# A change to a kernel

A Trainium2 kernel in raw Bass. Each change is traced through the code before it is run; then its result is given, and at the end why.

## The inputs

From the reference program:

~~~python
kernel_name = 'mk_perceiver_d1_seqx_r8_7da994'
~~~

The reference program's inputs, by name, type and shape:

~~~text
x: float32 [64, 32, 256]
ctx_512: float32 [64, 257, 64]
L0_xattn_Wq: float32 [2048, 256]
L0_xattn_w_kc_q: float32 [16, 128, 192]
L0_xattn_w_kc_kv: float32 [16, 128, 64]
L0_xattn_W_qr: float32 [16, 192, 64]
L0_xattn_W_kr: float32 [16, 64, 64]
L0_xattn_Wo: float32 [256, 2048]
L0_attn_q_w: float32 [2048, 256]
L0_attn_kr_w: float32 [256, 256]
L0_attn_down_w: float32 [256, 256]
L0_attn_upk_w: float32 [256, 256]
L0_attn_upv_w: float32 [512, 256]
L0_attn_o_w: float32 [256, 2048]
L0_ffn_w_gate: float32 [1024, 256]
L0_ffn_w_up: float32 [1024, 256]
L0_ffn_w_down: float32 [256, 1024]
~~~

## The kernel

This version passes the check below. Parts that the changes do not touch are left out, as marked.

~~~python
from contextlib import ExitStack
import concourse.bass as bass
from concourse import mybir
F32 = mybir.dt.float32
I32 = mybir.dt.int32
F32R = mybir.dt.float32r
ALU = mybir.AluOpType
ACT = mybir.ActivationFunctionType
AX = mybir.AxisListType
P = 128
D = 256
KD = D // P
NTOK = 64 * 32
NT = NTOK // P
BT = P // 32
EPS = 1e-5
NEWTON = 3
LN_STEPS = 4 + 2 * NEWTON
XP = 8
CH = 3
L = 257
LC = L // P
SG = 8
LAG = 6
SC_PAIRS = 16
SU = 4
HC = 8
FT = 256
NF = NTOK // FT
def at_least(eng, sem, value):
    if not isinstance(value, int) or value > 0:
        eng.wait_ge(sem, value)
def is_tile(t, n):
    return isinstance(t, int) and t == n
def wait_alone(eng, sem, value, tick):
    eng.wait_ge(sem, value)
    eng.sem_inc(tick, 1)
def perceiver(nc, a, out):
    ctx = ExitStack()
    with ctx:
        WORDS, ARENA = 53200, 37840
        W0, W1, U0 = 9840, 18032, 34672
        regions = {}
        for start, end in ((0, W0), (W0, W1), (W1, U0), (U0, ARENA), (ARENA, WORDS)):
            with nc.sbuf_tensor(f"rounded{start}", [P, end - start], F32R) as t:
                regions[start, F32R] = end, t
            regions[start, F32] = end, ctx.enter_context(nc.sbuf_tensor(f"words{start}", [P, end - start], F32))
        ps = ctx.enter_context(nc.psum_tensor("ps", [P, 8, 512], F32))
        def shaped(v, shape):
            if len(shape) == 2:
                v = v.rearrange("p (a b) -> p a b", a=shape[0])
            if len(shape) == 3:
                v = v.rearrange("p (a b c) -> p a b c", a=shape[0], b=shape[1])
            if len(shape) == 4:
                v = v.rearrange("p (a b c d) -> p a b c d", a=shape[0], b=shape[1], c=shape[2])
            return v
        top = [0]
        def count(shape):
            n = 1
            for w in shape:
                n *= w
            return n
        def place(start, *shape, kind=F32):
            for (first, k), (end, t) in regions.items():
                if k == kind and first <= start < end:
                    assert start + count(shape) <= end, (start, shape)
                    return shaped(t[:, start - first:start - first + count(shape)], shape)
        def rplace(start, *shape):
            return place(start, *shape, kind=F32R)
        def carve(*shape):
            start = top[0]
            top[0] += count(shape)
            assert top[0] <= ARENA, top[0]
            return place(start, *shape)
        ident = carve(P)
# ... lines 76 to 85 left out
        SCOS = carve(CH * P)
        SSIN = carve(CH * P)
        MASK = carve(32)
        EVEN = carve(2)
        wk0 = top[0] = W0
        WK = carve(KD, SU, P)
        wv0 = top[0]
        WV = carve(KD, 512)
        a0 = top[0]
        A = [rplace(a0, KD, XP, CH * P), rplace(ARENA, KD, XP, CH * P)]
        top[0] += KD * XP * CH * P
        o0 = top[0]
        SM = carve(XP, CH, P)
        W2 = carve(XP, D)
        XCOS = carve(CH, 32)
        XSIN = carve(CH, 32)
        KCOS = carve(2, L)
        NCOS = carve(LC, 2 * 64)
        SAME = carve(32)
        OWNP = carve(4)
        OWNB = carve(4)
# ... lines 107 to 115 left out
        rF0 = carve(2, HC * P)
        top[0] = o0
        WOS = carve(SC_PAIRS, D)
        s0 = top[0]
        top[0] = raw0
        RING = 3
        PAIR = 2 * D + CH * P + CH * P + P + 2 * 64 + 2 * D
        ring = carve(RING, PAIR)
        rdown = carve(KD, D)
        rupk = carve(KD, D)
        rupv = carve(KD, 512)
        rkrw = carve(KD, SG, 2 * 16)
        top[0] = raw0
        kraw = carve(2, 2, L)
        assert top[0] <= raw0 + PAIR
        at = carve(2, 2, L)
        nmax = carve(2, 2)
        rsum = carve(2, 2)
        rinv = carve(2, 2)
        aT = carve(2, 2, LC * P)
        gl = carve(D)
        rwide = carve(4, P)
        assert top[0] <= raw0 + 2 * PAIR
        top[0] = raw0 + 2 * PAIR
        nraw = carve(2, LC, 2 * 64)
        kvn = carve(BT, LC, 64)
        KT = place(ARENA + 6144, BT, L)
        xq = place(ARENA + 7184, 2, 2, 2 * BT, P)
        rsp = place(ARENA + 11280, 2, P)
        m1 = place(ARENA + 11536, 2, CH * FT)
        m2 = place(ARENA + 13072, CH * FT)
        kl = place(ARENA + 13840, P)
        klraw = place(ARENA + 13968, P)
        klcos = place(ARENA + 14096, P)
        klT = klraw
        WQS = place(a0, KD, SG, 2 * P)
        rq = place(s0, 2, 2, 4 * P)
        assert s0 + 8 * 2 * P <= raw0
        top[0] = raw0
        r1 = [carve(CH * 2 * P), carve(2 * 2 * P)]
        r2 = [carve(CH * 2 * P), carve(2 * 2 * P)]
        v = carve(2, 512)
        rk = carve(2, 2 * P)
        kz = carve(2, 2, 2, 2 * P)
        sm = carve(4, 2 * P)
        smax = carve(2, 8)
        ssum = carve(2, 8)
        srcp = carve(2, 8)
        top[0] = max(top[0], raw0 + 2 * PAIR + 2 * (LC + 2) * 128 + BT * (LC + 2) * 64 + 1072)
        ctxT = place(top[0], XP, P)
        ctxH = rplace(top[0], 2, 4, P)
        top[0] += XP * P
# ... lines 168 to 176 left out
        v = [v, carve(2, 512)]
        gs = place(top[0] - 2048, 4, 2 * D)
        GH = [rplace(hnT0 + NTOK // 2, HC * P), rplace(hnT0 + NTOK + NTOK // 2, HC * P),
              rplace(ARENA, HC * P), rplace(ARENA + NTOK, HC * P)]
        GL = [rplace(rf0, 2, HC * P), rplace(rf1, 2, HC * P)]
        WOH = [rplace(ARENA + 4096, SC_PAIRS, D), rplace(o0, SC_PAIRS, D)]
        WD = rplace(ARENA + 8192, 2, HC, D)
        rD = place(ARENA + 8192 + HC * D, HC, D)
        hF = rplace(ARENA + 12288, 2, KD, 2 * FT)
        hT = rplace(ARENA + 14336, 2, 2, FT)
        WQ = [rplace(ARENA, KD, SG, 2 * P), rplace(a0, KD, SG, 2 * P)]
        WKS = [rplace(ARENA + 12288, KD, SU, P), rplace(wk0, KD, SU, P)]
        WVS = [rplace(ARENA + 13312, KD, 512), rplace(wv0, KD, 512)]
        hU = [rplace(ARENA + 14336, 2, KD, FT), rplace(u0, 2, KD, FT)]
        def QB(c):
            return ps[:, c // 2, c % 2 * FT:c % 2 * FT + FT]
        def SC(t, p):
            late = is_tile(t, NT - 1) or is_tile(t, NT - 2)
            return ps[:, 0:2, 0:L] if late and p % 2 else ps[:, 2:4, 0:L]
        TR = ps[:, 4:6, 0:LC * P]
        LK = ps[:, 6, :]
        LKT = ps[:, 1, 0:64]
        AX_ = ps[:, 7, 256:256 + 32]
        QT = ps[:, 6, 0:FT]
        OPX = ps[:, 6, FT:FT + D]
        CX = ps[:, 7, 0:P]
        RB = ps[:, 7, P:2 * P]
        def LNT(bank):
            return ps[:, bank, 256:512].rearrange("p (k t) -> p k t", k=KD)
        SCS = ps[:, 2, 0:2 * P]
        QS = [ps[:, 0:2, :].rearrange("p a b -> p (a b)")[:, 0:CH * FT], ps[:, 3, :]]
        TRS = ps[:, 2, 2 * P:4 * P]
        AVS = ps[:, 4:6, 0:2 * P]
        AVP = AVS.rearrange("p h (k t) -> p h k t", k=4)
        def halves(c):
            return c.rearrange("p k (h t) -> p h k t", h=2)
        VPS = ps[:, 3, :]
        OPS = [ps[:, 7, 0:D], ps[:, 6, 0:D]]
        GU = ps[:, 0:2, :]
        def DN(odd):
            return ps[:, 2:4, 0:D] if odd else ps[:, 4:6, 0:D]
        def sem(name):
            return ctx.enter_context(nc.semaphore(name))
        ld_x = [sem("ld_x0"), sem("ld_x1")]
        ld_tab = sem("ld_tab")
        ld_w = [sem(f"ld_w{i}") for i in range(XP)]
        ld_v = sem("ld_v")
        ld_k = sem("ld_k")
# ... lines 225 to 237 left out
        h_hi = sem("h_hi")
        h_sum = sem("h_sum")
        fold_done = sem("fold_done")
        fold_evac = sem("fold_evac")
        fold_lo = sem("fold_lo")
        x_hi = sem("x_hi")
        x_lo = sem("x_lo")
        kz_roped = sem("kz_roped")
        kv_mul = sem("kv_mul")
        kv_roped = sem("kv_roped")
        qb_done = sem("qb_done")
        qb_first = sem("qb_first")
        rope_first = sem("rope_first")
        rope_mul = sem("rope_mul")
        rope_added = sem("rope_added")
        qt_done = sem("qt_done")
        q_ready = sem("q_ready")
        sc_done = sem("sc_done")
        mx_ready = sem("mx_ready")
        exp_done = sem("exp_done")
        ri_ready = sem("ri_ready")
        rwide_ready = sem("rwide_ready")
        rb_evac = sem("rb_evac")
        tr_done = sem("tr_done")
        tr_evac = sem("tr_evac")
        av_done = sem("av_done")
        cx_evac = sem("cx_evac")
        wo_hi = sem("wo_hi")
        wo_lo = sem("wo_lo")
        wd_hi = sem("wd_hi")
        wd_lo = sem("wd_lo")
        sctx_lo = sem("sctx_lo")
        w_hi = sem("w_hi")
        w_lo = sem("w_lo")
        u_hi = sem("u_hi")
        u_lo = sem("u_lo")
        sqk_done = sem("sqk_done")
        srope_mul = sem("srope_mul")
        srope_added = sem("srope_added")
        skeys_added = sem("skeys_added")
        keys_masked = sem("keys_masked")
        sscore_done = sem("sscore_done")
        smasked = sem("smasked")
        smax_ready = sem("smax_ready")
# ... lines 282 to 313 left out
        ax_ready = sem("ax_ready")
# ... lines 315 to 323 left out
        pool_tick = sem("pool_tick")
        glast = nc.dram_tensor("last_keys", (NT, 64, D), F32, kind="Internal").ap()
        block = ctx.enter_context(nc.Block())
        NFOLD = 4 * XP + 2 * KD
        FB = 4
        def fold_out(k, width):
            return ps[:, 2 + k % FB, 0:width]
        def raw(p):
            at, out = 0, []
            for n in (2 * D, CH * P, CH * P, P, 2 * 64, 2 * D):
                out.append(ring[:, p % RING, at:at + n])
                at += n
            return out
        def q_part(p, tp):
            j = (4 * (tp % 2) + (p - 1) // 2 + 7) % 8
            par = tp // 2 if tp % 2 == 0 and p == 1 else 1 - tp // 2
            return xq[:, par, j // 4, :, 32 * (j % 4):32 * (j % 4) + 32]
        def x_item(p):
            return 2 * (p // 4) + p % 2, p % 4 // 2
        def pre_units(step, first, end):
            for j in range(first, end):
                for i in range(2):
                    step(j // 4 - 2, 2 * (j % 4) + i, True, False, False, 2 + j // 4)
        def x_tiles(eng, step):
            for t in range(4):
                for p in range(XP):
                    step(t, p, True, True, t > 0, t, t // 2)
            for t in range(4, NT - 4):
                for p in range(XP):
                    step(t, p, True, True, True, t % 4, t // 2)
            for t in range(NT - 4, NT):
                for p in range(XP):
                    step(t, p, t < NT - 2, True, True, t % 4, t // 2)
        def s_tiles(eng, step):
            for r in range(2, 2 * SU):
                step(0, r, True, False, 0)
            for u in range(1, NF - 1):
                for r in range(2 * SU):
                    step(u, r, True, True, u % 2)
            for r in range(2 * SU):
                step(NF - 1, r, True, True, 1)
# ... lines 365 to 381 left out
        def item(r, lag):
            return (r - lag) % 8 // 2, (r - lag) % 2
        def alive(r, lag, cur, prev):
            return (r >= lag and cur) or (r < lag and prev)
        def w_raw(k):
            return (WK, WV)[k] if k < 2 else WQS[:, :, 2 * k - 4:2 * k - 2]
        def w_part(half, k):
            return (WKS, WVS)[k][half] if k < 2 else WQ[half][:, :, 2 * k - 4:2 * k - 2]
        @block.sync
        def _(sp):
            xt = a["x"].rearrange("b s d -> (b s) d").rearrange("(t p) d -> p t d", p=P)
            sp.dma_start(ring[:, 0], a["pairs"][0]).then_inc(ld_w[0], 16)
            sp.dma_start(ident, a["ident"]).then_inc(ld_x[0], 16)
            sp.dma_start(xres[:, 0:NT // 2], xt[:, 0:NT // 2]).then_inc(ld_x[0], 16)
            sp.dma_start(ring[:, 1], a["pairs"][1]).then_inc(ld_w[1], 16)
            sp.dma_start(xres[:, NT // 2:], xt[:, NT // 2:]).then_inc(ld_x[1], 16)
            sp.dma_start(klraw[0:64], a["kvn"][:, 0, LC]).then_inc(ld_l, 16)
            sp.dma_start(klcos[0:64], a["ncos"][0:1, LC].to_broadcast([64, P])).then_inc(ld_l, 16)
            sp.dma_start(XCOS, a["xcos"]).then_inc(ld_tab, 16)
            sp.dma_start(XSIN, a["xsin"]).then_inc(ld_tab, 16)
            sp.dma_start(KCOS, a["kcos"]).then_inc(ld_tab, 16)
            sp.dma_start(NCOS, a["ncos"][:, 0:LC]).then_inc(ld_tab, 16)
            for p in range(2, RING):
                sp.dma_start(ring[:, p], a["pairs"][p]).then_inc(ld_w[p], 16)
# ... lines 406 to 417 left out
            def save_last(k):
                sp.wait_ge(g_evac, k + 1)
                sp.dma_start(glast.rearrange("t (b e r) d -> e (t b) r d", b=BT, e=2)[:, :, 2 * k:2 * k + 2],
                             gs[:, k].rearrange("p (r d) -> p r d", r=2)).then_inc(g_saved, 16)
# ... lines 422 to 424 left out
            def load_keys(m, i):
                at_least(sp, kz_roped, m - 1)
                sp.dma_start(kraw[:, i], a["kvT"][m]).then_inc(ld_kr[i], 16)
            def load_rows(m, i):
                at_least(sp, kv_roped, m - 1)
                sp.dma_start(nraw[:, i], a["kvn"][m, :, 0:LC]).then_inc(ld_nr[i], 16)
            for m in range(2):
                load_keys(m, m)
                load_rows(m, m)
            def load_last(t):
                if t == 0:
                    sp.wait_ge(g_saved, 64)
                if t > 1:
                    sp.wait_ge(op_done, t - 1)
                sp.dma_start(gl[64 * (t % 2):64 * (t % 2) + 64], glast[t]).then_inc(ld_g[t % 2], 16)
# ... lines 440 to 473 left out
            def store(t, done):
                sp.wait_ge(fresid_done, done)
                sp.dma_start(ot[:, bass.ds(2 * t, 2)], xres[:, bass.ds(2 * t, 2)]).then_inc(ld_out, 16)
            with sp.Fori(0, NF) as t:
                store(t, 2 * t + 2)
            sp.wait_ge(ld_out, 16 * NF)
        @block.gpsimd
        def _(pool):
            def rope_transposed(i, loaded):
                pool.wait_ge(ld_kr[i], loaded)
                nc.gpsimd.tensor_tensor(kraw[:, i], kraw[:, i], KCOS, ALU.mult).then_inc(kv_mul, 1)
            def keys_sum(batch, slot):
                pool.wait_ge(kv_mul, batch + 1)
                nc.gpsimd.tensor_tensor(KT[:, slot], kraw[:, slot % 2, 0], kraw[:, slot % 2, 1],
                                        ALU.add).then_inc(kz_roped, 1)
            def rope_rows(slot, i, loaded, batch):
                pool.wait_ge(ld_nr[i], loaded)
                nc.gpsimd.tensor_tensor(nraw[:, i], nraw[:, i], NCOS, ALU.mult).then_inc(rows_mul, 1)
                pool.wait_ge(rows_mul, batch + 1)
                nc.gpsimd.tensor_tensor(kvn[:, slot], nraw[:, i, :, 0:64], nraw[:, i, :, 64:128],
                                        ALU.add).then_inc(kv_roped, 1)
            def split_x_lo(d, par):
                pool.wait_ge(x_hi, d + 1)
                nc.gpsimd.tensor_tensor(hU[par][:, 1], hnT[:, :, bass.ds(d * FT, FT)], hU[par][:, 0],
                                        ALU.subtract).then_inc(x_lo, 1)
            def split_lo(u, par):
                pool.wait_ge(u_hi, u + 1)
                nc.gpsimd.tensor_tensor(hU[par][:, 1], hnT[:, :, bass.ds(u * FT, FT)], hU[par][:, 0],
                                        ALU.subtract).then_inc(u_lo, 1)
            def step(t, p, has_q, has_a, has_prev, tp, d=0):
                n = 8 * t + p
                i = p % 2
                u = p // 2 % 2
                def add_products():
                    if has_q:
                        pool.wait_ge(rope_mul, n + 17)
                        cols = slice(FT, CH * FT) if i else slice(0, FT)
                        nc.gpsimd.tensor_tensor(m1[:, u, cols], m1[:, u, cols], m2[:, cols], ALU.add).then_inc(rope_added, 1)
                if is_tile(t, 0) and p == 0:
                    rope_transposed(0, 32)
                add_products()
                if has_a:
                    wait_alone(pool, ri_ready, n + 1, pool_tick)
                    nc.gpsimd.tensor_copy(rwide[:, p % 4].rearrange("p (e d) -> p e d", e=2),
                                          rinv[:, i].unsqueeze(2).to_broadcast([P, 2, 64])).then_inc(rwide_ready, 1)
                    b, half = x_item(p)
                    if p == 0 and has_prev:
                        pool.wait_ge(ax_ready, t)
                    nc.gpsimd.tensor_tensor(aw[:, 4 * b + half:4 * b + half + 3:2], at[:, i, :, L - 1], rinv[:, i],
                                            ALU.mult).then_inc(aw_ready, 1)
                if has_a and p == 7:
                    pool.wait_ge(aw_ready, n + 1)
                    nc.gpsimd.tensor_tensor(ax, aw.unsqueeze(2).to_broadcast([P, 4 * BT, 4]),
                                            OWNP.unsqueeze(1).to_broadcast([P, 4 * BT, 4]), ALU.mult).then_inc(ax_ready, 1)
                if has_a and p % 2 and not (is_tile(t, NT - 1) and p >= 3):
                    k = (p + 5) // 2
                    rope_transposed(k % 2, 32 * t + 16 * (k // 2 + 1))
                if has_a and p % 2 == 0 and not (is_tile(t, NT - 1) and p >= 4):
                    at_least(pool, sc_done, n - 1)
                    keys_sum(4 * t + p // 2 + 2, (p // 2 + 2) % 4)
                if has_a and p % 2 == 0 and (p or has_prev) and not (is_tile(t, NT - 1) and p == 6):
                    k = p // 2 + 1
                    if has_prev or p == 6:
                        pool.wait_ge(av_done, n - 3 if p % 4 else n - 4)
                    rope_rows(k % 4, k % 2, 32 * t + 16 * (k // 2 + 1), 4 * t + k)
                if has_a and tp % 2 and p == 5 and not is_tile(t, NT - 1) and not is_tile(t, NT - 3):
                    split_x_lo(d + 2, tp // 2)
                if is_tile(t, NT - 2) and p in (1, 5, 7):
# ... lines 542 to 545 left out
                    for k in {1: (0, 1), 5: (2, 3), 7: (4, 5)}[p]:
                        nc.gpsimd.tensor_copy(w_part(0, k), w_raw(k)).then_inc(w_hi, 1)
                if is_tile(t, NT - 1) and p == 6:
                    split_lo(0, 0)
            pool.wait_ge(ld_l, 32)
            nc.gpsimd.tensor_tensor(klraw[0:64], klraw[0:64], klcos[0:64], ALU.mult).then_inc(kl_mul, 1)
            pool.wait_ge(kl_mul, 1)
            for e in range(2):
                last = nc.gpsimd.tensor_tensor(kl[0:64, 64 * e:64 * e + 64], klraw[0:64, 0:64], klraw[0:64, 64:128], ALU.add)
            last.then_inc(kl_ready, 1)
            pool.wait_ge(kl_ready, 1)
            nc.gpsimd.memset(klT, 0.0).then_inc(klT_zero, 1)
            split_x_lo(0, 0)
            pre_units(step, 0, XP - 1)
# ... lines 560 to 569 left out
            x_tiles(pool, step)
            pool.wait_ge(av_done, XP * NT)
            nc.gpsimd.memset(kz, 0.0).then_inc(bd_zero, 1)
            def s_step(u, r, cur, prev, par):
                n = 8 * u + r
                w, g = r // 2, r % 2
                def add():
                    if r == 0 and not prev:
                        pool.wait_ge(op_done, NT)
                    pool.wait_ge(srope_mul, n + 1)
                    a1, a2 = (x[g][:, 0:4 * P].rearrange("p (c t s) -> p c t s", c=2, s=32) for x in (r1, r2))
                    if g == 0:
                        nc.gpsimd.tensor_tensor(rk[:, w % 2], r1[0][:, 4 * P:], r2[0][:, 4 * P:],
                                                ALU.add).then_inc(skeys_added, 1)
                    nc.gpsimd.tensor_tensor(rq[:, w % 2, g].rearrange("p (t c s) -> p c t s", c=2, s=32), a1, a2,
                                            ALU.add).then_inc(srope_added, 1)
                i = r % 2
                scores, before = (sm[:, k % 4].rearrange("p (g t) -> p g t", g=8) for k in (r, r + 3))
                def weigh(n):
                    pool.wait_ge(srcp_ready, n - 1)
                    nc.gpsimd.tensor_tensor(before, before, srcp[:, 1 - i].unsqueeze(2).to_broadcast([P, 8, 32]),
                                            ALU.mult).then_inc(sweights_ready, 1)
                if alive(r, 3, cur, prev):
                    weigh(n - 1)
                if alive(r, 2, cur, prev):
                    pool.wait_ge(smax_ready, n - 1)
                    nc.gpsimd.tensor_tensor(scores, scores, smax[:, i].unsqueeze(2).to_broadcast([P, 8, 32]),
                                            ALU.subtract).then_inc(sshifted, 1)
                if cur:
# ... lines 599 to 601 left out
                if cur and not prev and r in (2, 4, 5):
                    if r == 2:
                        pool.wait_ge(ld_o, 16)
                    for k in {2: (0,), 4: (1,), 5: (2, 3)}[r]:
                        four = slice(4 * k, 4 * k + 4)
                        nc.gpsimd.tensor_copy(WOH[0][:, four], WOS[:, four]).then_inc(wo_hi, 1)
                if not cur and r < 2:
                    if r == 0:
                        pool.wait_ge(ld_d, 16)
                    rows = slice(4 * r, 4 * r + 4)
                    nc.gpsimd.tensor_copy(WD[:, 0, rows], rD[:, rows]).then_inc(wd_hi, 1)
                if is_tile(u, NF - 1) and g:
                    pool.wait_ge(wf_hi, w + 1)
                    nc.gpsimd.tensor_tensor(GL[w // 2][:, w % 2], rF[w // 2][:, w % 2], GH[w], ALU.subtract).then_inc(wf_lo, 1)
            s_step(0, 0, True, False, 0)
            s_step(0, 1, True, False, 0)
            s_tiles(pool, s_step)
            def f_step(t, j, cur, prev, after, odd):
                n = HC * t + j
                if cur:
                    if not isinstance(n, int) or n > 1:
                        wait_alone(pool, down_done, n - 1, pool_tick)
                    wait_alone(pool, h_sum, n + 1, pool_tick)
                    nc.gpsimd.tensor_copy(hT[:, j % 2, 0], hid[:, j % 2]).then_inc(h_hi, 1)
            f_tiles(pool, s_step, f_step)
        @block.scalar
        def _(act):
            def lnT_out(count, t, bank=6):
                wait_alone(act, lnT_done, count, act_tick)
                nc.scalar.copy(hnT[:, :, bass.ds(t * P, P)], LNT(bank)).then_inc(lnT_evac, 1)
            def split_hi(u, par):
                nc.scalar.copy(hU[par][:, 0], hnT[:, :, bass.ds(u * FT, FT)]).then_inc(u_hi, 1)
            def lnF_out(count, t, half, bank=6):
                wait_alone(act, lnT_done, count, act_tick)
                nc.scalar.copy(hF[:, 0, :, bass.ds(t % 2 * FT + half * P, P)], LNT(bank)).then_inc(lnT_evac, 1)
            def split_x_hi(d, par):
                nc.scalar.copy(hU[par][:, 0], hnT[:, :, bass.ds(d * FT, FT)]).then_inc(x_hi, 1)
            def step(t, p, has_q, has_a, has_prev, tp, d=0):
                n = 8 * t + p
                i = p % 2
                if i and (has_q or is_tile(t, NT - 2) and p == 1) and not (is_tile(t, -2) and p == 1):
                    act.wait_ge(qt_done, 4 * t + (p - 1) // 2 + 8)
                    nc.scalar.copy(q_part(p, tp), QT.rearrange("p (b s) -> p b s", b=2 * BT)).then_inc(q_ready, 1)
                if has_a:
                    act.wait_ge(mx_ready, n + 1)
                    at_least(act, tr_done, n - 1)
                    at_least(act, aw_ready, n - 1)
                    for e in range(2):
                        nc.scalar.activation(at[:, i, e], SC(t, p)[:, e], ACT.Exp, bias=nmax[:, i, e:e + 1],
                                             accum_out=rsum[:, i, e:e + 1]).then_inc(exp_done, 1)
                if (p and has_a) or (not p and has_prev):
                    act.wait_ge(tr_done, n)
                    at_least(act, av_done, n - 2)
                    nc.scalar.copy(aT[:, 1 - i], TR).then_inc(tr_evac, 1)
                if (p >= 2 and has_a) or (p < 2 and has_prev):
                    act.wait_ge(av_done, n - 1)
                    at_least(act, cx_evac, n - 3)
                    nc.scalar.copy(rsp[:, i], RB).then_inc(rb_evac, 1)
                if isinstance(t, int) and t < 0 and p % 4 == 3:
                    k = 2 * t + 4 + p // 4
                    act.wait_ge(g_done, k + 1)
                    nc.scalar.copy(gs[:, k], LK).then_inc(g_evac, 1)
                if has_a and isinstance(t, int) and (is_tile(t, NT - 1) and p == 7 or p == 0 and t > 1):
                    k = t - 1 if p else t - 2
                    act.wait_ge(lnT_done, NT + k)
                    wait_alone(act, ln_bias, k + 1, act_tick)
                    nc.scalar.activation(hn[:, 0], xres[:, k], ACT.Identity, bias=nbias, scale=rstd[:, 0]).then_inc(hn_ready, 1)
                if has_a and (is_tile(t, NT - 1) and p == 7 or p == 1 and t > 1):
                    lnT_out(t + NT if p == 7 else t + NT - 1, t - 1 if p == 7 else t - 2, 6)
                if has_a and tp % 2 and p == 3 and not is_tile(t, NT - 1) and not is_tile(t, NT - 3):
                    split_x_hi(d + 2, tp // 2)
                if is_tile(t, NT - 1) and p == 5:
                    split_hi(0, 0)
            k = 0
            for p in range(XP):
                for kc in range(KD):
                    act.wait_ge(fold_done, k + 1)
                    nc.scalar.copy(A[0][:, kc, p, :], fold_out(k, CH * P)).then_inc(fold_evac, 1)
                    k += 1
                    if p and kc == 1:
                        lnT_out(2 * p - 1, 2 * p - 2, 7)
                act.wait_ge(fold_done, k + 1)
                nc.scalar.copy(SM[:, p].rearrange("p c m -> p (c m)"), fold_out(k, CH * P)).then_inc(fold_evac, 1)
                k += 1
                act.wait_ge(fold_done, k + 1)
                nc.scalar.copy(W2[:, p], fold_out(k, D)).then_inc(fold_evac, 1)
                k += 1
                if p:
                    lnT_out(2 * p, 2 * p - 1, 7)
                if p == 1:
                    act.wait_ge(klT_done, 1)
                    act.wait_ge(klT_zero, 1)
                    for e in range(2):
                        half = slice(64 * e, 64 * e + 64)
                        last = nc.scalar.copy(klT[half, half], LKT[half])
                    last.then_inc(klT_evac, 1)
                if p in (1, 2):
# ... lines 699 to 715 left out
            for kc in range(KD):
                act.wait_ge(fold_done, k + 1)
                nc.scalar.copy(WV[:, kc], fold_out(k, 512)).then_inc(fold_evac, 1)
                k += 1
            x_tiles(act, step)
            act.wait_ge(ld_s2, 64)
            def s_step(u, r, cur, prev, par):
# ... lines 723 to 737 left out
                def spread_weights():
                    if alive(r, 4, cur, prev):
                        act.wait_ge(strans_done, n - 3)
                        if alive(r, 2, cur, prev):
                            act.wait_ge(smasked, n - 1)
                        at_least(act, sav_done, n - 5)
                        for k in range(2):
                            dst = bd[:, 1 - g].rearrange("p k (c b s) -> p k c b s", c=2, b=2)[:, :, :, k]
                            last = nc.scalar.mul(dst, TRS.rearrange("p (k c s) -> p k c s", k=4, c=2), EVEN[:, k:k + 1])
                        last.then_inc(bd_act, 1)
# ... lines 748 to 752 left out
                if alive(r, 5, cur, prev):
                    act.wait_ge(sav_done, n - 4)
                    at_least(act, sproj_done, n - 5)
                    nc.scalar.copy(halves(ctxH[:, g]), AVP).then_inc(sctx_evac, 1)
                if g:
                    spread_weights()
# ... lines 759 to 761 left out
                if r in (2, 4) and cur:
                    act.wait_ge(v_done, 2 * u + r // 2)
                    if u > 1:
                        act.wait_ge(sav_done, 8 * (u - 1))
                    nc.scalar.copy(v[par][:, r // 2 - 1], VPS).then_inc(v_evac, 1)
                if cur and not prev and r == 4:
                    lnT_out(2 * NT, NT - 1, 6)
                if is_tile(u, NF - 1) and not g:
                    if r == 0:
                        act.wait_ge(ld_f, 32)
                    if r == 4:
                        act.wait_ge(sqk_done, 8 * u + 4)
                    nc.scalar.copy(GH[w], rF[w // 2][:, w % 2]).then_inc(wf_hi, 1)
                if not cur and r == 0:
                    for k in range(2):
# ... lines 777 to 782 left out
            def f_step(t, j, cur, prev, after, odd):
                n = HC * t + j
                if cur:
                    act.wait_ge(gu_done, n + 1)
                    at_least(act, h_sum, n - 1)
                    nc.scalar.activation(sil[:, j % 2], GU[:, j % 2, 0:FT], ACT.Silu).then_inc(silu_done, 1)
                if after and j in (4, 6):
                    lnF_out(2 * NT + 2 * t + 3 + j // 6, t + 1, j // 6)
            f_tiles(act, s_step, f_step)
        @block.tensor
        def _(pe):
            def product(o, w, x, first=True, last=True):
                n = len(w)
                for j, ((wh, wl), (xh, xl)) in enumerate(zip(w, x)):
                    nc.tensor.matmul(o, wh, xh, start=first and j == 0, stop=False)
                    nc.tensor.matmul(o, wh, xl, start=False, stop=False)
                    ins = nc.tensor.matmul(o, wl, xh, start=False, stop=last and j == n - 1)
                return ins
            def fold_bank(i):
                at_least(pe, fold_evac, i - FB + 1)
                at_least(pe, fold_lo, min(2 * XP, 2 * ((i - FB) // 4) + min(2, (i - FB) % 4 + 1)))
            def ln_transposes(count, half, bank=6):
                pe.wait_ge(hn_ready, count)
                for kc in range(KD):
                    last = nc.tensor.transpose(LNT(bank)[:, kc], hn[:, half, kc * P:(kc + 1) * P], ident)
                last.then_inc(lnT_done, 1)
            def step(t, p, has_q, has_a, has_prev, tp, d=0):
                n = 8 * t + p
                i = p % 2
                if has_a:
                    b, half = x_item(p)
                    if tp % 2 == 0:
# ... lines 815 to 817 left out
                    if is_tile(t, NT - 2) and p == 1:
                        pe.wait_ge(rope_mul, XP * NT)
                    at_least(pe, exp_done, 2 * n - 2 if is_tile(t, NT - 1) or is_tile(t, NT - 2) and p else 2 * n)
                    for e in range(2):
                        rows = slice(64 * e, 64 * e + 64)
                        last = nc.tensor.matmul(SC(t, p)[:, e], xq[rows, tp // 2, half, 4 * (tp % 2) + b], KT[rows, b],
                                                start=True, stop=True)
                    last.then_inc(sc_done, 1)
                if has_q:
# ... lines 827 to 838 left out
                    x = hU[1 - tp // 2]
                    for c in (1, 2) if i else (0,):
                        cols = slice(c * P, (c + 1) * P)
                        last = product(QB(c),
                                       [(A[0][:, kc, j, cols], A[1][:, kc, j, cols]) for kc in range(KD)],
                                       [(x[:, 0, kc], x[:, 1, kc]) for kc in range(KD)])
                        if c == 1:
                            last.then_inc(qb_first, 1)
                    last.then_inc(qb_done, 1)
                if p == 2 and has_prev:
                    pe.wait_ge(cx_evac, 8 * t)
                    if t > 1:
                        pe.wait_ge(lnT_evac, t + NT - 1)
                    pe.wait_ge(q_ready, 4 * t + 8 if not isinstance(t, int) else min(64, 4 * t + 8))
                    for pr in range(XP):
                        nc.tensor.matmul(OPX, ctxT[:, pr], W2[:, pr], start=pr == 0, stop=False)
                    pe.wait_ge(ae_ready, t)
                    pe.wait_ge(ld_g[1 - tp % 2], 16 * ((t + 1) // 2))
                    own = slice(64 * (1 - tp % 2), 64 * (1 - tp % 2) + 64)
                    nc.tensor.matmul(OPX, ae[own], gl[own], start=False, stop=True).then_inc(op_done, 1)
                if (p and has_a) or (not p and has_prev):
                    pe.wait_ge(exp_done, 2 * n)
                    at_least(pe, tr_evac, n - 1)
                    for e in range(2):
                        for c in range(LC):
                            last = nc.tensor.transpose(TR[:, e, c * P:(c + 1) * P], at[:, 1 - i, e, c * P:(c + 1) * P], ident)
                    last.then_inc(tr_done, 1)
                values = (p >= 2 and has_a) or (p < 2 and has_prev)
                slot, half = x_item((p + 6) % 8)
                if values:
                    pe.wait_ge(rwide_ready, n - 1)
                    at_least(pe, cx_evac, n - 2)
                    nc.tensor.transpose(RB, rwide[:, (p + 6) % 4], ident)
                    if p == 1:
                        pe.wait_ge(ax_ready, t)
                        own = slice(64 * (1 - tp % 2), 64 * (1 - tp % 2) + 64)
                        nc.tensor.matmul(AX_[own], ax.rearrange("p a g -> p (a g)"), SAME, start=True, stop=True)
                    pe.wait_ge(tr_evac, n - 1)
                    if half == 0:
                        pe.wait_ge(kv_roped, 4 * t + slot + 1)
                    for c in range(LC):
                        for e in range(2):
                            last = nc.tensor.matmul(CX[64 * e:64 * e + 64, :], kvn[:, slot, c],
                                                    aT[:, i, e, c * P:(c + 1) * P],
                                                    start=c == 0, stop=c == LC - 1)
                    last.then_inc(av_done, 1)
                if isinstance(t, int) and t < 0 and p % 4 == 3:
                    j = 4 * (t + 2) + p // 2
                    pe.wait_ge(q_ready, j)
                    nc.tensor.matmul(LK, klT, W2[:, j - 1:j + 1].rearrange("p r d -> p (r d)"), start=True,
                                     stop=True).then_inc(g_done, 1)
                if has_a and (is_tile(t, NT - 1) and p == 7 or p == 1 and t > 1):
                    pe.wait_ge(q_ready, min(64, 4 * t + p // 2 + 8))
                    ln_transposes(t + NT if p == 7 else t + NT - 1, 0, 6)
                if i == 0 and (has_q or is_tile(t, NT - 2) and p == 0) and not (is_tile(t, -2) and p == 0):
                    if isinstance(t, int) and (t < 0 or t == 0 and p == 0) and p % 4 == 0:
                        pe.wait_ge(g_evac, 2 * t + 4 + p // 4)
                    j = (4 * (tp % 2) + p // 2 + 7) % 8
                    pe.wait_ge(rope_added, n + 16)
                    at_least(pe, q_ready, 4 * t + p // 2 + 7)
                    if p == 2 and has_prev:
                        pe.wait_ge(op_evac, t)
                    for c, e in ((0, 0), (1, 1), (2, 0), (2, 1)):
                        last = nc.tensor.matmul(QT[64 * e:64 * e + 64], SM[:, j, c, 64 * e:64 * e + 64],
                                                m1[:, 1 - p // 2 % 2, c * FT:(c + 1) * FT], start=c < 2, stop=c == 2)
                    last.then_inc(qt_done, 1)
            def first_rows(t):
                at_least(pe, lnT_evac, t)
                ln_transposes(t + 1, t % 2, 7)
            k = 0
            for p in range(XP):
                pe.wait_ge(ld_w[p], 16)
                Wq, kcq, qr, kr, kckv, Wo = raw(p)
                for kc in range(KD):
# ... lines 913 to 915 left out
                    for e in range(2):
                        q = Wq[:, e * D + kc * P:e * D + (kc + 1) * P]
                        nc.tensor.matmul(o[:, e * P:(e + 1) * P], q, kcq[:, e * P:(e + 1) * P], start=True, stop=True)
                        last = nc.tensor.matmul(o2[:, :, e], q, w2[:, :, e], start=True, stop=True)
                    last.then_inc(fold_done, 1)
                    k += 1
# ... lines 922 to 937 left out
                if p == 1:
                    pe.wait_ge(kl_ready, 1)
                    nc.tensor.transpose(LKT, kl[0:64], ident[0:64, 0:64]).then_inc(klT_done, 1)
                if p == 2:
                    pe.wait_ge(klT_evac, 1)
# ... lines 943 to 961 left out
            pe.wait_ge(lnT_evac, 2 * NT - 1)
            pe.wait_ge(exp_done, 2 * XP * NT)
            pe.sem_inc(sproj_done, 1)
            def s_step(u, r, cur, prev, par):
# ... lines 966 to 1079 left out
        def _(dve):
            def ln_part(part, count, t, half=0):
# ... lines 1082 to 1090 left out
                elif part == 3:
                    nc.vector.tensor_scalar(rstd[:, 0].bitcast(I32), var[:, 0].bitcast(I32), -0.5, float(0x5F3759DF),
                                            ALU.mult, ALU.add)
                    nc.vector.tensor_scalar(nhalf[:, 0], var[:, 0], -0.5, None, ALU.mult).then_inc(ln_step, 1)
                elif part < LN_STEPS and part % 2 == 0:
                    nc.vector.tensor_scalar(corr[:, 0], rstd[:, 0], rstd[:, 0], nhalf[:, 0], ALU.mult,
                                            ALU.mult).then_inc(ln_step, 1)
                elif part < LN_STEPS:
                    nc.vector.tensor_scalar(rstd[:, 0], corr[:, 0], 1.5, rstd[:, 0], ALU.add,
                                            ALU.mult).then_inc(ln_step, 1)
                else:
                    wait_alone(dve, lnT_done, count + NT - half, dve_tick)
                    wide, deep = (v.rearrange("p (k two) -> p two k", two=2) for v in (hn[:, half], row))
                    nc.vector.tensor_scalar(wide, deep, mv[:, 0, 0:1], rstd[:, 0], ALU.subtract,
                                            ALU.mult).then_inc(hn_ready, 1)
            def lnF_rest(count, t, half, bank=6):
                dve.wait_ge(lnT_evac, count)
                tok = bass.ds(t % 2 * FT + half * P, P)
                nc.vector.tensor_tensor(hF[:, 1, :, tok], LNT(bank), hF[:, 0, :, tok], ALU.subtract).then_inc(lnF_lo, 1)
            def first_statistics(half):
                h = slice(half * NT // 2, (half + 1) * NT // 2)
                steps = [(3 * NEWTON + 4) * half]
                def chained(ins):
                    steps[0] += 1
                    ins.then_inc(pre_step, 1)
                    dve.wait_ge(pre_step, steps[0])
# ... lines 1117 to 1124 left out
                nc.vector.tensor_scalar(rstd[:, h].bitcast(I32), var[:, h].bitcast(I32), -0.5, float(0x5F3759DF),
                                        ALU.mult, ALU.add)
                chained(nc.vector.tensor_scalar(nhalf[:, h], var[:, h], -0.5, None, ALU.mult))
                for m in range(NEWTON):
                    chained(nc.vector.tensor_tensor(corr[:, h], rstd[:, h], rstd[:, h], ALU.mult))
                    chained(nc.vector.tensor_tensor(corr[:, h], corr[:, h], nhalf[:, h], ALU.mult))
                    chained(nc.vector.scalar_tensor_tensor(rstd[:, h], corr[:, h], 1.5, rstd[:, h], ALU.add, ALU.mult))
            def fold_rest(p):
                for kc in range(KD):
                    dve.wait_ge(fold_evac, 4 * p + kc + 1)
                    nc.vector.tensor_tensor(A[1][:, kc, p, :], fold_out(4 * p + kc, CH * P), A[0][:, kc, p, :],
                                            ALU.subtract).then_inc(fold_lo, 1)
            fold_rest(0)
            first_statistics(0)
            def w_rest(k):
                dve.wait_ge(w_hi, k + 1)
                nc.vector.tensor_tensor(w_part(1, k), w_raw(k), w_part(0, k), ALU.subtract).then_inc(w_lo, 1)
            def step(t, p, has_q, has_a, has_prev, tp, d=0):
                n = 8 * t + p
                i = p % 2
                def reciprocals():
                    dve.wait_ge(exp_done, 2 * n + 2)
                    at_least(dve, aw_ready, n - 1)
                    nc.vector.reciprocal(rinv[:, i], rsum[:, i]).then_inc(ri_ready, 1)
                def context(m, t, p, tp, i):
                    dve.wait_ge(av_done, m - 1)
                    if p == 2:
                        at_least(dve, op_done, t)
                    b, half = x_item((p + 6) % 8)
                    dst = ctxT[:, 4 * half:4 * half + 4, 32 * b:32 * b + 32]
                    dve.wait_ge(rb_evac, m - 1)
                    nc.vector.tensor_tensor(dst, CX.rearrange("p (g s) -> p g s", g=4),
                                            rsp[:, i].rearrange("p (g s) -> p g s", g=4), ALU.mult).then_inc(cx_evac, 1)
                    if p == 1:
                        own = slice(64 * (1 - tp % 2), 64 * (1 - tp % 2) + 64)
                        nc.vector.tensor_tensor(ae[own].rearrange("p (b s) -> p b s", b=BT),
                                                AX_[own].unsqueeze(1).to_broadcast([64, BT, 32]),
                                                OWNB[own].unsqueeze(2).to_broadcast([64, BT, 32]),
                                                ALU.mult).then_inc(ae_ready, 1)
                def norm(slot):
                    last = is_tile(t, NT - 1)
                    if has_prev and has_a and p >= 3:
                        part, k = (3 * (p - 3) + slot, t - 1) if last else (2 * (p - 3) + slot, t - 1)
                        if slot < (3 if last else 2) and part < LN_STEPS:
                            if part == 0:
                                wait_alone(dve, op_evac, t, dve_tick)
                            if part == 3 and k:
                                dve.wait_ge(hn_ready, NT + k)
                            ln_part(part, k, k)
                    if has_a and slot == 0 and (last and p == 7 or p == 0 and t > 1):
                        k = t - 1 if p else t - 2
                        wait_alone(dve, ln_step, LN_STEPS * (k + 1), dve_tick)
                        nc.vector.tensor_scalar(nbias, mv[:, 0, 0:1], rstd[:, 0], -1.0, ALU.mult,
                                                ALU.mult).then_inc(ln_bias, 1)
                if i and ((p >= 3 and has_a) or (p < 3 and has_prev)):
                    context(n - 1, t, p - 1, tp, 0)
                if has_a:
                    dve.wait_ge(sc_done, n + 1)
                    nc.vector.reduce_max(nmax[:, i], SC(t, p), AX.X, negate=True).then_inc(mx_ready, 1)
                norm(0)
                if has_q:
# ... lines 1186 to 1189 left out
                    for c in (1, 2) if i else (0,):
# ... lines 1191 to 1195 left out
                        q, r1v, r2v = (v.rearrange("p (b s) -> p b s", b=2 * BT)
                                       for v in (QB(c), m1[:, u, cols], m2[:, cols]))
                        cos = XCOS[:, c].unsqueeze(1).to_broadcast([P, 2 * BT, 32])
                        sin = XSIN[:, c].unsqueeze(1).to_broadcast([P, 2 * BT, 32])
                        nc.vector.tensor_tensor(r1v, q, cos, ALU.mult)
                        nc.vector.tensor_tensor(r2v[0:64], q[64:128], sin[0:64], ALU.mult)
                        if p == 0 and has_a:
                            reciprocals()
                        last = nc.vector.tensor_tensor(r2v[64:128], q[0:64], sin[64:128], ALU.mult)
                        if c == 1:
                            last.then_inc(rope_first, 1)
# ... lines 1207 to 1228 left out
            def last_residual():
                dve.wait_ge(op_done, NT)
                nc.vector.tensor_tensor(xres[:, NT - 1], xres[:, NT - 1], OPX, ALU.add).then_inc(op_evac, 1)
            for p in range(XP):
                if p > 1:
                    fold_rest(p)
                for t in (2 * p, 2 * p + 1):
                    at_least(dve, lnT_done, t - 1)
                    nc.vector.tensor_scalar(hn[:, t % 2], xres[:, t], mv[:, t, 0:1], rstd[:, t], ALU.subtract,
                                            ALU.mult).then_inc(hn_ready, 1)
                if p == 0:
                    fold_rest(1)
# ... lines 1241 to 1255 left out
            def s_step(u, r, cur, prev, par):
                n = 8 * u + r
                w, g = r // 2, r % 2
                def norm(slot):
                    if cur and not prev and r in (2, 3) and 6 * (r - 2) + slot <= LN_STEPS:
                        if r == 2 and slot == 0:
                            dve.wait_ge(op_evac, NT)
                        ln_part(6 * (r - 2) + slot, NT - 1, NT - 1)
                    if is_tile(u, NF - 1) and r < 4 and 6 * (r % 2) + slot <= LN_STEPS:
                        ln_part(6 * (r % 2) + slot, NT + r // 2, r // 2, r // 2)
# ... lines 1266 to 1302 left out
                def last_products():
                    if cur:
                        nc.vector.tensor_tensor(x2[64:128], q[0:64], sin[64:128].to_broadcast(half),
                                                ALU.mult).then_inc(srope_mul, 1)
                if g:
                    last_products()
# ... lines 1309 to 1343 left out
            def f_step(t, j, cur, prev, after, odd):
                n = HC * t + j
                def norm(slot):
                    part = 4 * (j % 3) + slot
                    if after and j < 6 and part <= LN_STEPS:
                        ln_part(part, NT + 2 * t + 2 + j // 3, 2 * t + 2 + j // 3)
# ... lines 1350 to 1355 left out
                if cur:
                    dve.wait_ge(silu_done, n + 1)
                    at_least(dve, hidden_ready, n - 1)
                    nc.vector.tensor_tensor(hid[:, j % 2], GU[:, j % 2, FT:2 * FT], sil[:, j % 2],
                                            ALU.mult).then_inc(h_sum, 1)
                norm(0)
                if (j and cur) or (not j and prev):
# ... lines 1363 to 1369 left out
def _layout(x, ctx, Wq, kcq, kckv, Wqr, Wkr, Wo, q_w, kr_w, down, upk, upv, o_w, wg, wu, wd):
    import numpy as np
    f = np.float32
    C = np.ascontiguousarray
    r = np.arange(P)
    def angles(n, dims, width):
        return (np.arange(n, dtype=f)[:, None] * (f(1) / f(10000) ** (np.arange(0, width, 2, dtype=f) / f(width)))[None, :])[:, dims]
# ... lines 1377 to 1401 left out
    both = np.stack([ctx, ctx[:, :, sw]], 1)
    o["kvT"] = C(np.tile(both.transpose(0, 3, 1, 2), (1, 2, 1, 1)))
    ang = angles(L, np.arange(64) // 2, 64)
    cs = np.stack([np.cos(ang), np.sin(ang) * sign])
    o["kcos"] = C(np.tile(cs.transpose(2, 0, 1), (2, 1, 1))).astype(f)
    def chunks(v):
        o = np.zeros(v.shape[:-3] + (P, LC + 2, 2, 64), f)
        for c in range(LC):
            o[..., :, c, :, :] = np.moveaxis(v[..., c * P:(c + 1) * P, :], -3, -2)
        for e in range(2):
            o[..., e, LC + e, :, :] = v[..., L - 1, :]
        return o.reshape(v.shape[:-3] + (P, LC + 2, 128))
# ... lines 1414 to 1422 left out
    ang = angles(32, j, 64).T[:, np.tile(np.arange(32), BT)]
# ... lines 1424 to 1433 left out
def kernel(x, ctx_512, L0_xattn_Wq, L0_xattn_w_kc_q, L0_xattn_w_kc_kv, L0_xattn_W_qr, L0_xattn_W_kr, L0_xattn_Wo,
# ... lines 1435 to 1445 left out
    aps = {k: nc.dram_tensor(f"in_{k}", v.shape, F32, kind="ExternalInput").ap() for k, v in arrays.items()}
    o = nc.dram_tensor("out_0", (64, 32, D), F32, kind="ExternalOutput").ap()
# ... lines 1448 to 1451 left out
~~~

## The check

Each version is built for the chip and then run in the instruction-level simulator with its race detector on. The run must end, and the outputs must be finite and agree with the reference within bounds. A version can fail by a data race, a semaphore race, a deadlock, NaN or inf, wrong values, a read of memory that it has not written, or a refusal by the build. The simulator fills memory that was never written with NaN and refuses most reads of bytes that still belong to an earlier tile.

## Change 1, to the kernel above

~~~diff
--- before.py
+++ after.py
@@ -134,14 +134,12 @@
         rinv = carve(2, 2)
         aT = carve(2, 2, LC * P)
         gl = carve(D)
-        rwide = carve(4, P)
         assert top[0] <= raw0 + 2 * PAIR
         top[0] = raw0 + 2 * PAIR
         nraw = carve(2, LC, 2 * 64)
         kvn = carve(BT, LC, 64)
         KT = place(ARENA + 6144, BT, L)
         xq = place(ARENA + 7184, 2, 2, 2 * BT, P)
-        rsp = place(ARENA + 11280, 2, P)
         m1 = place(ARENA + 11536, 2, CH * FT)
         m2 = place(ARENA + 13072, CH * FT)
         kl = place(ARENA + 13840, P)
@@ -200,7 +198,6 @@
         QT = ps[:, 6, 0:FT]
         OPX = ps[:, 6, FT:FT + D]
         CX = ps[:, 7, 0:P]
-        RB = ps[:, 7, P:2 * P]
         def LNT(bank):
             return ps[:, bank, 256:512].rearrange("p (k t) -> p k t", k=KD)
         SCS = ps[:, 2, 0:2 * P]
@@ -256,8 +253,7 @@
         mx_ready = sem("mx_ready")
         exp_done = sem("exp_done")
         ri_ready = sem("ri_ready")
-        rwide_ready = sem("rwide_ready")
-        rb_evac = sem("rb_evac")
+        normed = sem("normed")
         tr_done = sem("tr_done")
         tr_evac = sem("tr_evac")
         av_done = sem("av_done")
@@ -513,9 +509,7 @@
                     rope_transposed(0, 32)
                 add_products()
                 if has_a:
-                    wait_alone(pool, ri_ready, n + 1, pool_tick)
-                    nc.gpsimd.tensor_copy(rwide[:, p % 4].rearrange("p (e d) -> p e d", e=2),
-                                          rinv[:, i].unsqueeze(2).to_broadcast([P, 2, 64])).then_inc(rwide_ready, 1)
+                    pool.wait_ge(ri_ready, n + 1)
                     b, half = x_item(p)
                     if p == 0 and has_prev:
                         pool.wait_ge(ax_ready, t)
@@ -642,6 +636,11 @@
                 if i and (has_q or is_tile(t, NT - 2) and p == 1) and not (is_tile(t, -2) and p == 1):
                     act.wait_ge(qt_done, 4 * t + (p - 1) // 2 + 8)
                     nc.scalar.copy(q_part(p, tp), QT.rearrange("p (b s) -> p b s", b=2 * BT)).then_inc(q_ready, 1)
+                if (p and has_a) or (not p and has_prev):
+                    act.wait_ge(ri_ready, n)
+                    for e in range(2):
+                        last = nc.scalar.mul(at[:, 1 - i, e, 0:LC * P], at[:, 1 - i, e, 0:LC * P], rinv[:, 1 - i, e:e + 1])
+                    last.then_inc(normed, 1)
                 if has_a:
                     act.wait_ge(mx_ready, n + 1)
                     at_least(act, tr_done, n - 1)
@@ -653,10 +652,6 @@
                     act.wait_ge(tr_done, n)
                     at_least(act, av_done, n - 2)
                     nc.scalar.copy(aT[:, 1 - i], TR).then_inc(tr_evac, 1)
-                if (p >= 2 and has_a) or (p < 2 and has_prev):
-                    act.wait_ge(av_done, n - 1)
-                    at_least(act, cx_evac, n - 3)
-                    nc.scalar.copy(rsp[:, i], RB).then_inc(rb_evac, 1)
                 if isinstance(t, int) and t < 0 and p % 4 == 3:
                     k = 2 * t + 4 + p // 4
                     act.wait_ge(g_done, k + 1)
@@ -857,7 +852,7 @@
                     own = slice(64 * (1 - tp % 2), 64 * (1 - tp % 2) + 64)
                     nc.tensor.matmul(OPX, ae[own], gl[own], start=False, stop=True).then_inc(op_done, 1)
                 if (p and has_a) or (not p and has_prev):
-                    pe.wait_ge(exp_done, 2 * n)
+                    pe.wait_ge(normed, n)
                     at_least(pe, tr_evac, n - 1)
                     for e in range(2):
                         for c in range(LC):
@@ -866,9 +861,7 @@
                 values = (p >= 2 and has_a) or (p < 2 and has_prev)
                 slot, half = x_item((p + 6) % 8)
                 if values:
-                    pe.wait_ge(rwide_ready, n - 1)
                     at_least(pe, cx_evac, n - 2)
-                    nc.tensor.transpose(RB, rwide[:, (p + 6) % 4], ident)
                     if p == 1:
                         pe.wait_ge(ax_ready, t)
                         own = slice(64 * (1 - tp % 2), 64 * (1 - tp % 2) + 64)
@@ -1152,9 +1145,7 @@
                         at_least(dve, op_done, t)
                     b, half = x_item((p + 6) % 8)
                     dst = ctxT[:, 4 * half:4 * half + 4, 32 * b:32 * b + 32]
-                    dve.wait_ge(rb_evac, m - 1)
-                    nc.vector.tensor_tensor(dst, CX.rearrange("p (g s) -> p g s", g=4),
-                                            rsp[:, i].rearrange("p (g s) -> p g s", g=4), ALU.mult).then_inc(cx_evac, 1)
+                    nc.vector.tensor_copy(dst, CX.rearrange("p (g s) -> p g s", g=4)).then_inc(cx_evac, 1)
                     if p == 1:
                         own = slice(64 * (1 - tp % 2), 64 * (1 - tp % 2) + 64)
                         nc.vector.tensor_tensor(ae[own].rearrange("p (b s) -> p b s", b=BT),
~~~

### Trace

**Step 1. The diff, in order.**
- Layout: `rwide` (carve 4×128 words) and `rsp` (ARENA+11280) go away. `RB` (bank 7, columns 128:256) goes away.
- Semaphores: `rwide_ready` and `rb_evac` are replaced by `normed`.
- Pool `step`: `wait_alone` on `ri_ready` becomes a plain wait. The copy into `rwide` is removed.
- Act `step`: two `nc.scalar.mul` on `at[:, 1-i, e, 0:256]` by `rinv[:, 1-i, e:e+1]` are added, and the last increments `normed`. The copy of `RB` to `rsp` is removed with its waits `av_done n-1` and `cx_evac n-3`.
- PE `step`: the transposes wait `normed n` in place of `exp_done 2n`. The `rwide_ready` wait and the `RB` transpose are removed.
- DVE `context`: the wait `rb_evac m-1` is removed, and the multiply becomes a `tensor_copy` of `CX` into `ctxT`.

**Step 2. Layout.** `rwide` was the last carve before `top[0] = raw0 + 2 * PAIR`, so no later address moves. In words from raw0: kraw 0–1028, at 1028–2056, nmax, rsum and rinv to 2068, aT to 3092, gl to 3348. `rsp` was placed at an absolute address. Both asserts only loosen.

**Step 3. Arithmetic.** Formerly row (e,d), column q of `CX` was multiplied by rinv[q,e], which came through the transpose of `rwide`. Now row q of `at` is multiplied by rinv[q,e] before its transpose, which is the same factor applied before a linear product. Is the final key scaled twice? Pool reads `at[:, i, :, L - 1]`, column 256, and multiplies by `rinv`. The mul covers `0:LC * P`, columns 0 to 255. Column 256 is scaled once, and pool and act touch disjoint words.

**Step 4. Is `rinv` ready, and are the exponentials complete, when the mul reads?** Act at step n waits `ri_ready n`. The reciprocal of item m lifts the count to m+1, so item n-1 gives n. At n=1 this is 1, at n=64 it is 64, and at the trailing n=128 it is 128. That reciprocal waited `exp_done 2(n-1)+2 = 2n`, so both Exp writes of item n-1 have completed. The read-after-write on the Act queue therefore goes through semaphores and does not lean on issue order. The Trainium skill's page on the Vector engine warns that a ScalarE accumulator result can be read stale without such a wait; here a wait exists.

**Step 5. `normed` counts.** There is one increment per executed block. The guard `(p and has_a) or (not p and has_prev)` matches the PE transposes' guard word for word. In the pre-units has_a and has_prev are False, so nothing fires. The first increment is at t=0, p=1 and gives 1, which PE expects at n=1. At t=1, p=0, it is 8 on both sides. Only the second mul carries the increment. The Trainium skill's PSUM page calls the ScalarE queue strict FIFO, and an increment attached to an engine instruction fires on its completion, so the first mul is behind it.

**Step 6. Overwriting `at`.** Exp of item n writes `at[i]`, last used by item n-2. Act waits `tr_done n-1` (PE has transposed item n-2, which itself needed `normed n-1`) and `aw_ready n-1` (pool has read column 256). The transposes of item n-1 read after `normed n`. These waits cover the new write from both sides.

**Step 7. Overwriting `rinv` and `rsum`.** Reciprocal n writes `rinv[i]`. The earlier readers are pool's product for item n-2, held by `aw_ready n-1`, and the new mul for item n-2 at Act step n-1. The reciprocal waits `exp_done 2n+2`; Exp n waited `tr_done n-1`, which needed `normed n-1`. So the mul read first. `rsum[i]` is rewritten by Exp n after `aw_ready n-1`, and pool's product still waits `ri_ready`, so the reciprocal has read it.

**Step 8. Waits lost on Act.** `av_done n-1` is gone. The `aT` copy keeps `at_least(act, av_done, n - 2)`: it writes the slot of item n-3, whose product brings `av_done` to n-2. Does `split_x_hi` at p==3 need the removed wait? It writes the `hU` half that the previous pair of tiles used. Act has waited `mx_ready n+1`, hence `sc_done n+1`, a PE instruction behind those products. `lnT_out` and the q copy have their own waits.

**Step 9. Bank 7.** PE writes `CX` and `AX_`; DVE reads them. At step n PE waits `cx_evac n-2` before either write. The `AX_` read follows the `CX` copy on DVE and raises `ae_ready`; could PE's `CX` write at p=2 meet it? PE at p=2 waits `ae_ready t` before the last matmul of the projection, which precedes the values block. In `step` Act no longer reads this bank, so one reader is gone there. `CX` itself is read after `av_done m-1`, exactly the product of item m-2.

**Step 10. Waits lost on PE and pool.** `normed n` implies `exp_done 2n`, so later PE work loses nothing. Score matmuls keep their own `exp_done` wait. `rwide_ready` guarded only `rwide`. On pool the plain `ri_ready` wait precedes the `aw` product; no printed line waits on `pool_tick`.

**Step 11. Can the new wait close a cycle?** Act n needs the DVE reciprocal n-1. That reciprocal needs Exp n-1 (Act n-1) and `aw_ready n-2` (pool n-3); before it in printed DVE code stand `sc_done n` and a context needing at most `av_done n-2`. PE step n-1 reaches that with `normed n-1` and `tr_evac n-2`, both earlier Act work. The q copy at odd p needs `qt_done` from PE step n-1, which needs `normed n-1` and the rotation sums of step n-2 by pool. `lnT_out` at p==1 needs PE step p=1, whose transposes need the mul at the start of the same Act step, already issued. Every dependence points backwards. Parts of DVE `step`, including the other reciprocal calls, are left out; pool already needs reciprocal n at its own step n.

**Step 12. The handover to self-attention.** `r2[0]` spans raw0+1280–2048 and overlays `at[1]`, which holds item 127. The mul now writes there at n=128. The PE transposes come after it through `normed 128`, so any order that protected their reads also covers the mul. The same holds for its read of `rinv`. The call sites of that trailing step are left out; both engines use the same guard in `step`.

**Step 13. Legality.** `nc.scalar.mul` with a `[P, 1]` scalar already appears in `spread_weights`. The in-place mul is SBUF to SBUF, fp32. `tensor_copy` takes PSUM `[128,4,32]` into SBUF of the same shape on VectorE, which may read PSUM. No printed line still uses a removed name.

**Step 14. Weighing.** No fault was found. The riskiest new access is the in-place mul of `at[1-i]` with `rinv[1-i]`; `act.wait_ge(ri_ready, n)` in front and `pe.wait_ge(normed, n)` behind close it, and `at_least(act, tr_done, n - 1)` protects reuse. What remains is in lines not printed. The version is expected to pass.

Verdict before the run: it passes the check (chance of passing: 88 in 100).

### Result

The version passed the check.

## Why change 1 passed

A near version failed with a data race:

~~~text
PsumBankConflict: PSUM bank conflict (core 0): PE WRITE(ps) and the earlier DVE READ(ps) both use PSUM bank 7, partitions 0-31, and nothing orders them: the earlier instruction is DVE instruction #228 and engine PE is only synchronized with DVE instructions through #227.
Prior Instruction I-14467 : DVE TensorCopy wait:S[av_done]>=7 out=[dt.float32@words18032_set+14130:[[16640, 128], [128, 4], [1, 32]]] in=[dt.float32@ps_set+3584:[[4096, 128], [1, 128]]]  update:S[cx_evac]++1
[cut]
~~~

From that version to this one:

~~~diff
--- before.py
+++ after.py
@@ -862,4 +862,5 @@
                 slot, half = x_item((p + 6) % 8)
                 if values:
+                    at_least(pe, cx_evac, n - 2)
                     if p == 1:
                         pe.wait_ge(ax_ready, t)
@@ -867,5 +868,4 @@
                         nc.tensor.matmul(AX_[own], ax.rearrange("p a g -> p (a g)"), SAME, start=True, stop=True)
                     pe.wait_ge(tr_evac, n - 1)
-                    at_least(pe, cx_evac, n - 2)
                     if half == 0:
                         pe.wait_ge(kv_roped, 4 * t + slot + 1)
~~~

The easiest place to break is PSUM bank 7. `CX` occupies columns 0:128 and `AX_` columns 256:288 of the same bank. This change removes the `RB` transpose, which had stood first after `at_least(pe, cx_evac, n - 2)`, and keeps that wait ahead of both remaining writers.

Take t=1, p=1, so n=9. DVE's `context(8, ...)` waits `av_done` 7, copies `CX` to `ctxT` and raises `cx_evac` to 7. PE waits `cx_evac` 7, and only then writes `AX_[own]` with `own` = rows 0:64.

The near version put that wait below the `AX_` matmul, after `tr_evac n - 1`. Its message names the prior read exactly: a DVE TensorCopy with `wait:S[av_done]>=7` and `update:S[cx_evac]++1`. The PE writer is cut off; likely it is the `AX_` matmul of n=9, since the `CX` matmuls still came after the wait. `ax_ready` and the PE waits before it do not wait for that copy.

The deciding rule is in the message and in the Trainium skill's PSUM page: two engines must not touch one bank and 32-partition quadrant together, even at disjoint columns. The arithmetic holds too. Each row of `at` is scaled once over columns 0:256 before its transpose, between `act.wait_ge(ri_ready, n)` and `pe.wait_ge(normed, n)`.

On a chip. No chip run of this version is shown, and a pass in the simulator leaves that open.

The trace in hindsight. The forecast was right. Step 9 decided it: "At step n PE waits cx_evac n-2 before either write" is the order the near version lost. It noticed that both tensors share bank 7, but ranked the in-place mul in step 14 as the riskier access. One clause of step 2 is inexact: "Both asserts only loosen" holds only for the assert that followed `rwide`; the assert after `kraw` stands ahead of the removed carve and is unchanged. The recounts agree: `normed` is 1 at n=1, 8 at n=8 and 128 at n=128; `gl` ends at raw0+3348. Steps 11 and 12 leaned partly on left-out lines, namely the other reciprocal calls and the trailing call sites. The pass shows no hang and no reported race there under the simulator. The overwritten `hU` half of step 8 is likewise unreported.

To carry over. When one of several writers to a PSUM bank is removed, check that the wait which guarded it still precedes every remaining writer of that bank and quadrant, including a conditional matmul at other columns.
